# A change to a kernel

A Trainium2 kernel in raw Bass. Each change is traced through the code before it is run; then its result is given, and at the end why.

## The kernel

This version passes the check below. Parts that the changes do not touch are left out, as marked.

~~~python
from contextlib import ExitStack, nullcontext
import concourse.bass as bass
from concourse import mybir
P = 128
D = 1024
KC = D // P
HALF = 512
BATCHES = 4
SEQ = 1024
TILES = BATCHES * SEQ // P
TPB = SEQ // P
BODY = 2 * TPB
# ... lines 13 to 27 left out
def dense_phase(nc, kind, io, wall, ident):
    low_rank = kind in "BD"
    project = kind == "B"
    rank = io["rank"] if low_rank else 0
    with ExitStack() as ctx:
        def sb(name, shape, dt=F32):
            return ctx.enter_context(nc.sbuf_tensor(f"{kind}_{name}", shape, dt))
        def psum(name, shape):
            return ctx.enter_context(nc.psum_tensor(f"{kind}_{name}", shape, F32))
        def sem(name):
            return ctx.enter_context(nc.semaphore(f"{kind}_{name}"))
# ... lines 39 to 42 left out
        stats = sb("stats", [P, 2, 2, 6])
        mean_var = sb("mean_var", [P, 2, 2])
        var_eps = sb("var_eps", [P, 2])
        rstd = sb("rstd", [P, 2])
        shift = sb("shift", [P, 2])
        minus_half = sb("minus_half", [P, 1])
# ... lines 49 to 57 stand in the diff
            ps_x = psum("ps_x", [P, D])
            ps_w = psum("ps_w", [P, HALF])
        if project:
            y_hi = sb("y_hi", [P, KC, 2 * P], F32R)
            y_lo = sb("y_lo", [P, KC, 2 * P], F32R)
            h_out = sb("h_out", [P, 2, 2 * P])
# ... lines 64 to 72 left out
        mv_ready = sem("mv_ready")
        ve_ready = sem("ve_ready")
        rstd_ready = sem("rstd_ready")
        shift_ready = sem("shift_ready")
        normed = sem("normed")
# ... lines 78 to 88 stand in the diff
        w_diag = sem("w_diag")
        w_product = sem("w_product")
        w_summed = sem("w_summed")
        w_hi_ready = sem("w_hi_ready")
        w_lo_ready = sem("w_lo_ready")
# ... lines 94 to 97 left out
        h_evacuated = sem("h_evacuated")
        h_stored = [sem(f"h_stored{s}") for s in range(2)]
        def steps(eng, step):
            with eng.Fori(0, TILES // BODY) as turn:
                for j in range(BODY):
# ... lines 103 to 115 stand in the diff
            def load_x(t):
                if low_rank:
                    sp.wait_ge(x_turned, t)
                else:
# ... lines 120 to 152 stand in the diff
            steps(sp, step)
        @block.tensor
        def _(pe):
            def turn_x(t):
                pe.wait_ge(x_loaded, 16 * (t + 1))
# ... lines 158 to 162 left out
            def product(t, j, par, h):
# ... lines 164 to 167 left out
                cols = slice(h * HALF, (h + 1) * HALF)
                s = j % 2
                for k in range(KC):
                    pe.matmul(ps_out[h][:], x_hi[:, s, k], wall[:, par, 0, k, cols], start=(k == 0), stop=False)
                    pe.matmul(ps_out[h][:], x_hi[:, s, k], wall[:, par, 1, k, cols], start=False, stop=False)
# ... lines 173 to 189 stand in the diff
                pe.wait_ge(y_lo_ready, t + 1)
                for k in range(KC):
                    last = pe.transpose(ps_y[:, k * P:(k + 1) * P], row[:, j % 2, k * P:(k + 1) * P], ident[:])
                last.then_inc(y_turned, 1)
            def project_pair(pair):
                pe.wait_ge(y_hi_ready, 2 * pair + 3)
                pe.wait_ge(y_lo_ready, 2 * pair + 3)
                pe.wait_ge(h_evacuated, pair + 1)
                for k in range(KC):
                    pe.matmul(ps_h[:], io["win_hi"][:, k], y_hi[:, k], start=(k == 0), stop=False)
                    pe.matmul(ps_h[:], io["win_hi"][:, k], y_lo[:, k], start=False, stop=False)
                    last = pe.matmul(ps_h[:], io["win_lo"][:, k], y_hi[:, k], start=False, stop=(k == KC - 1))
# ... lines 202 to 210 stand in the diff
                if low_rank:
                    guard, now = only_in(pe, 0, j == BODY - 1, turn)
# ... lines 213 to 229 stand in the diff
                        turn_y(BODY * now + j - 1, j + 1)
            steps(pe, step)
            if project:
                turn_y(TILES - 1, 1)
                project_pair(TILES // 2 - 1)
        @block.scalar
        def _(act):
            def split_x(t, j):
                if low_rank:
                    act.wait_ge(x_turned, t + 1)
                else:
                    act.wait_ge(x_loaded, 16 * (t + 1))
                if not (isinstance(t, int) and t < 2):
                    act.wait_ge(mm_done, 2 * (t - 1))
# ... lines 244 to 262 stand in the diff
                act.wait_ge(stored[j % 2], 16 * (TPB * turn + j // 2))
                act.activation(row[:, j % 2, h * HALF:(h + 1) * HALF], ps_out[h][:], ACT.Identity)\
                   .then_inc(evacuated[h], 1)
            def normalise(t, j):
                s = j % 2
                act.wait_ge(shift_ready, t + 1)
                act.activation(row[:, s], row[:, s], ACT.Identity, bias=shift[:, s:s + 1],
                               scale=rstd[:, s:s + 1]).then_inc(normed, 1)
                act.wait_ge(normed, t + 1)
                act.dma_start(io["out"][t], row[:, s]).then_inc(stored[s], 16)
            def split_y(t, j):
                act.wait_ge(y_turned, t + 1)
                act.activation(y_hi[:, :, (j % 2) * P:(j % 2 + 1) * P],
                               ps_y[:].rearrange("p (k t) -> p k t", k=KC), ACT.Identity)\
                   .then_inc(y_hi_ready, 1)
            def evacuate_h(turn, j):
                q = (j - 3) // 2
                slot = q % 2
                pair = TPB * turn + q
                act.wait_ge(h_done, pair + 1)
                act.wait_ge(h_stored[slot], 16 * (TPB // 2 * turn + q // 2 + 1))
                act.activation(h_out[:, slot], ps_h[:], ACT.Identity, bias=io["bin"][:]).then_inc(h_evacuated, 1)
                act.wait_ge(h_evacuated, pair + 2)
                act.dma_start(io["h"][:, bass.ds(2 * P * pair, 2 * P)] if not isinstance(pair, int)
                              else io["h"][:, 2 * P * pair:2 * P * (pair + 1)], h_out[:, slot])\
# ... lines 288 to 319 stand in the diff
                        split_y(BODY * now + j - 1, j + 1)
                if not low_rank:
                    evacuate(turn, j, 1)
            steps(act, step)
            normalise(TILES - 1, 1)
# ... lines 325 to 332 left out
        def _(dve):
# ... lines 334 to 338 left out
                nc.vector.memset(stats[:, 0, 0, 4:5], 0.0).then_inc(h_stored[1], 16)
            def split_x(t, j):
                dve.wait_ge(hi_ready, t + 1)
                src = ps_x if low_rank else x_in
                s = j % 2
# ... lines 344 to 376 stand in the diff
                s = j % 2
                cols = slice(h * HALF, (h + 1) * HALF)
                if low_rank:
                    dve.wait_ge(mm_done, 2 * t + h + 1)
                    dve.wait_ge(stored[s], 16 * (TPB * turn + j // 2))
                    dve.tensor_tensor(row[:, s, cols], ps_out[h][:], bias[:, cols], ALU.add)\
                       .then_inc(evacuated[h], 1)
                dve.wait_ge(evacuated[h], t + 1)
                dve.bn_stats(stats[:, s, h], row[:, s, cols]).then_inc(stats_ready, 1)
            def aggregate(t, j):
                s = j % 2
                due = dve.compute_val(2 * t + 2)
                dve.wait_ge(const_ready, 1)
                dve.wait_ge(stats_ready, due)
                dve.bn_aggr(mean_var[:, s], stats[:, s].rearrange("p a b -> p (a b)")).then_inc(mv_ready, 1)
            def split_y(t, j):
                dve.wait_ge(y_hi_ready, t + 2)
                cols = slice((j % 2) * P, (j % 2 + 1) * P)
                dve.tensor_tensor(y_lo[:, :, cols], ps_y[:].rearrange("p (k t) -> p k t", k=KC),
# ... lines 396 to 408 stand in the diff
                    guard, now = only_in(dve, 1, True, turn)
                    with guard:
                        half_stats(now - 1, BODY - 1, 1)
                        aggregate(BODY * now - 1, 1)
                else:
                    half_stats(turn, j - 1, 1)
                    aggregate(t - 1, j - 1)
# ... lines 416 to 432 stand in the diff
                        split_y(BODY * now + j - 1, j + 1)
            steps(dve, step)
            half_stats(TILES // BODY - 1, BODY - 1, 1)
            aggregate(TILES - 1, 1)
            if project:
                split_y(TILES - 1, 1)
        @block.gpsimd
        def _(pool):
            pool.memset(minus_half[:], -0.5).then_inc(const_ready, 1)
            pool.wait_ge(const_ready, 1)
            with pool.Fori(0, TILES // 2) as pair:
                for s in range(2):
                    t = 2 * pair + s
                    due = pool.compute_val(t + 1)
                    pool.wait_ge(const_ready, 1)
                    pool.wait_ge(mv_ready, due)
                    pool.tensor_scalar(var_eps[:, s:s + 1], mean_var[:, s, 1:2], EPS, 1.0, ALU.add, ALU.mult)\
# ... lines 450 to 455 left out
                    pool.tensor_scalar(shift[:, s:s + 1], mean_var[:, s, 0:1], rstd[:, s:s + 1], -1.0,
                                       ALU.mult, ALU.mult).then_inc(shift_ready, 1)
def setup_phase(nc, io, wall, ident, persist):
    with ExitStack() as ctx:
        def sb(name, shape, dt=F32):
            return ctx.enter_context(nc.sbuf_tensor(f"S_{name}", shape, dt))
        def sem(name):
            return ctx.enter_context(nc.semaphore(f"S_{name}"))
        NB = D // 32
        w_in = sb("w_in", [P, 2, D])
# ... lines 466 to 481 left out
        w_loaded = [sem(f"w_loaded{s}") for s in range(2)]
# ... lines 483 to 499 left out
        def _(sp):
            for k in range(KC):
# ... lines 502 to 506 left out
                sp.dma_start(m_in[:, s], io["mask_t"][k]).then_inc(m_loaded[s], 16)
                sp.dma_start(w_in[:, s], io["w0_t"][k]).then_inc(w_loaded[s], 16)
        @block.scalar
        def _(act):
            act.dma_start(win_in[:], io["win_t"]).then_inc(small_loaded, 16)
            act.dma_start(bias_in[:], io["bias_stack"]).then_inc(small_loaded, 16)
            act.dma_start(starts[:], io["starts"].partition_broadcast(48)).then_inc(small_loaded, 16)
            for k in range(KC):
                s = k % 2
                act.wait_ge(diag_ready, k + 1)
                act.activation(wall[:, 1, 0, k], w_in[:, s], ACT.Identity).then_inc(hi_ready, 1)
            act.wait_ge(win_ready, 1)
            act.activation(persist["win_hi"][:].rearrange("p k d -> p (k d)"),
                           win_in[:].rearrange("p k d -> p (k d)"), ACT.Identity).then_inc(win_hi_ready, 1)
        @block.gpsimd
        def _(pool):
# ... lines 523 to 535 left out
            for k in range(KC):
                s = k % 2
                pool.wait_ge(on_ready, k + 1)
                pool.wait_ge(w_loaded[s], 16 * (k // 2 + 1))
                w = w_in[:, s].rearrange("p (n c) -> p n c", n=NB)
                pool.tensor_tensor(w, w, block_on[:, s].unsqueeze(2).broadcast_to([P, NB, 32]), ALU.mult)\
                    .then_inc(masked, 1)
        @block.tensor
        def _(pe):
# ... lines 545 to 555 left out
        def _(dve):
            def block_sums(k):
# ... lines 558 to 561 left out
                dve.tensor_reduce(block_sum[:, s], m_in[:, s].rearrange("p (n c) -> p n c", n=NB), AX, ALU.add)\
# ... lines 563 to 569 left out
            def finish(k):
# ... lines 571 to 573 left out
                diag = w_in[:, s, k * P:(k + 1) * P]
                dve.tensor_tensor(diag, diag, ident[:], ALU.add).then_inc(diag_ready, 1)
                dve.wait_ge(hi_ready, k + 1)
                dve.tensor_tensor(wall[:, 1, 1, k], w_in[:, s], wall[:, 1, 0, k].bitcast(F32), ALU.subtract)\
# ... lines 578 to 592 left out
            after(dve.tensor_reduce(win_mean[:], win_in[:], AX, ALU.add))
            after(dve.tensor_scalar(win_mean[:], win_mean[:], 1.0 / P, None, ALU.mult))
            dve.tensor_tensor(win_in[:], win_in[:], win_mean[:].unsqueeze(2).broadcast_to([P, KC, P]), ALU.subtract)\
               .then_inc(win_ready, 1)
            dve.tensor_scalar(centre[:], ident[:], -1.0 / P, None, ALU.add).then_inc(centre_ready, 1)
            for b in range(BATCHES):
                after(dve.tensor_scalar(below[:, b], starts[:], float(b), None, ALU.is_le))
            after(dve.tensor_reduce(count[:], below[:], AX, ALU.add))
            after(dve.tensor_tensor(adapter[:, 0:1], adapter[:, 0:1], adapter[:, 1:2], ALU.add))
            after(dve.tensor_scalar(adapter[:, 0:1], adapter[:, 0:1], 2.0, None, ALU.add))
            after(dve.memset(persist["coef"][:48, BATCHES:BATCHES + 1], 0.0))
            after(dve.tensor_scalar(persist["coef"][:48, 0:BATCHES], count[:], adapter[:, 0:1], None, ALU.is_equal))
# ... lines 605 to 607 left out
            after(dve.tensor_tensor(persist["win_lo"][:], win_in[:], persist["win_hi"][:].bitcast(F32), ALU.subtract))
VECS = ["phz_re", "phz_im", "lc_re", "lc_im", "sc_lin", "ln1_w", "ln1_b", "ln2_w", "ln2_b"]
LEVELS = 10
def prepare_phase(nc, io, ident, m):
    with ExitStack() as ctx:
        def sb(name, shape, dt=F32):
            return ctx.enter_context(nc.sbuf_tensor(f"T_{name}", shape, dt))
        def sem(name):
            return ctx.enter_context(nc.semaphore(f"T_{name}"))
# ... lines 617 to 653 left out
        def _(sp):
            sp.dma_start(vec[:], io["vec"]).then_inc(loaded, 16)
            sp.dma_start(m["w1"][:], io["mlp1_t"]).then_inc(loaded, 16)
            sp.dma_start(m["w2"][:], io["mlp2_t"]).then_inc(loaded, 16)
            sp.dma_start(m["b1"][:], io["mlp_b1"]).then_inc(loaded, 16)
            sp.dma_start(lnl[:], io["lnl"]).then_inc(loaded, 16)
            sp.dma_start(m["wout"][:], io["wout_t"]).then_inc(loaded, 16)
            sp.dma_start(bout[:], io["bout"]).then_inc(row_loaded, 16)
        @block.gpsimd
        def _(pool):
# ... lines 664 to 668 left out
        def _(act):
# ... lines 670 to 672 left out
            act.activation(m["wout_hi"][:], m["wout"][:], ACT.Identity).then_inc(wout_hi_ready, 1)
            act.wait_ge(row_ready, 2)
            act.activation(m["row_hi"][:], brow[:], ACT.Identity).then_inc(row_hi_ready, 1)
        @block.tensor
        def _(pe):
# ... lines 678 to 688 left out
        def _(dve):
# ... lines 690 to 699 left out
            mark(dve.tensor_tensor(sq_re[:], v("phz_re"), v("phz_re"), ALU.mult))
            after(dve.tensor_tensor(sq_im[:], v("phz_im"), v("phz_im"), ALU.mult))
            after(dve.tensor_tensor(r2[:], sq_re[:], sq_im[:], ALU.add))
            dve.tensor_scalar(r2_safe[:], r2[:], 1e-37, None, ALU.max).then_inc(r2_ready, 1)
            after(dve.tensor_scalar(is_zero[:], r2[:], 1e-30, None, ALU.is_le))
            after(dve.tensor_scalar(fix[:], is_zero[:], -1.0, 1.0, ALU.mult, ALU.add))
            dve.wait_ge(r_inv_ready, 1)
            dve.tensor_tensor(radius[:], r2[:], r_inv[:], ALU.mult).then_inc(radius_ready, 1)
            dve.wait_ge(radius_ready, 1)
            after(dve.tensor_tensor(r_inv[:], r_inv[:], fix[:], ALU.mult))
            after(dve.tensor_tensor(sq_re[:], v("phz_re"), r_inv[:], ALU.mult))
# ... lines 711 to 758 left out
            dve.tensor_scalar(m["wout"][:], m["wout"][:], lnl[:, 0:1], None, ALU.mult).then_inc(wout_ready, 1)
            for h in range(2):
                cols = slice(h * HALF, (h + 1) * HALF)
                dve.tensor_tensor(brow[:, cols], ps_row[h][:], bout[:, cols], ALU.add).then_inc(row_ready, 1)
# ... lines 763 to 776 left out
def small_model_phase(nc, io, ident, m):
    with ExitStack() as ctx:
        def sb(name, shape, dt=F32):
            return ctx.enter_context(nc.sbuf_tensor(f"M_{name}", shape, dt))
        def psum(name):
            return ctx.enter_context(nc.psum_tensor(f"M_{name}", [P, HALF], F32))
        def sem(name):
            return ctx.enter_context(nc.semaphore(f"M_{name}"))
# ... lines 785 to 840 left out
        w_hi_ready, w_lo_ready = sem("w_hi_ready"), sem("w_lo_ready")
# ... lines 842 to 860 left out
        def first(n, count):
            return isinstance(n, int) and n < count
        block = ctx.enter_context(nc.Block())
        @block.sync
        def _(sp):
            sp.dma_start(h[:], io["h"]).then_inc(h_loaded, 16)
        @block.tensor
        def _(pe):
# ... lines 869 to 878 left out
            def hidden(q):
                def part(n, layer, place):
                    if q == 0:
                        pe.wait_ge(z2_hi_ready, n + 1)
                        pe.wait_ge(z2_lo_ready, n + 1)
                        if place == 0:
                            pe.wait_ge(w_hi_ready, 2 * n + 2 * UNITS)
                            pe.wait_ge(w_lo_ready, 2 * n + 2 * UNITS)
                    if q >= 2 or not first(n, 1):
                        pe.wait_ge(g_ready, FCH * n + q - 1)
                    s = place % 2
                    cols = slice(q * P, (q + 1) * P)
                    bank = ps_f[q % 2]
                    pe.matmul(bank[:], w1_hi[:, cols], z2_hi[:, s], start=True, stop=False)
                    pe.matmul(bank[:], w1_hi[:, cols], z2_lo[:, s], start=False, stop=False)
                    pe.matmul(bank[:], w1_lo[:, cols], z2_hi[:, s], start=False, stop=True).then_inc(f_done, 1)
                return part
            def back(q):
                def part(n, layer, place):
                    pe.wait_ge(g_hi_ready, FCH * n + q + 1)
                    pe.wait_ge(g_lo_ready, FCH * n + q + 1)
                    if q == 0:
                        pe.wait_ge(h_ready, n + UNITS)
                    s = q % 2
                    cols = slice(q * P, (q + 1) * P)
                    pe.matmul(ps_o[:], w2_hi[:, cols], g_hi[:, s], start=(q == 0), stop=False)
                    pe.matmul(ps_o[:], w2_hi[:, cols], g_lo[:, s], start=False, stop=False)
                    pe.matmul(ps_o[:], w2_lo[:, cols], g_hi[:, s], start=False, stop=(q == FCH - 1))\
                      .then_inc(o_done, 1)
# ... lines 908 to 929 left out
        def _(act):
            def split_y(n, layer, place):
                act.wait_ge(mixed, n)
                if place == 0:
                    src = m["mix"][:, layer] if isinstance(layer, int) else \
                        m["mix"][:, bass.ds(layer, 1)].rearrange("p a d -> p (a d)")
                    act.activation(mix_hi[:], src, ACT.Identity).then_inc(mix_hi_ready, UNITS)
                act.wait_ge(y_ready, n + 1)
                act.activation(y_hi[:], y[:], ACT.Identity).then_inc(y_hi_ready, 1)
# ... lines 939 to 946 left out
            def split_weights(n, layer, place):
                if place == 0:
                    act.wait_ge(o_done, FCH * n)
                    for w, w_hi in ((m["w1"], w1_hi), (m["w2_flat"], w2_hi)):
                        src = w[:, layer] if isinstance(layer, int) else \
                            w[:, bass.ds(layer, 1)].rearrange("p a d -> p (a d)")
                        act.activation(w_hi[:], src, ACT.Identity).then_inc(w_hi_ready, UNITS)
            def silu_hidden(q):
                def part(n, layer, place):
                    if q >= 2 or not first(n, 1):
                        act.wait_ge(g_lo_ready, FCH * n + q - 1)
                    due = act.compute_val(FCH * n + q + 1)
                    act.wait_ge(consts, 2)
                    act.wait_ge(f_done, due)
                    b1 = m["b1"][:, :, q]
                    act.activation(g[:, q % 2], ps_f[q % 2][:], ACT.Silu, bias=of_layer(b1, layer))\
                       .then_inc(g_ready, 1)
                return part
            def split_g(q):
                def part(n, layer, place):
                    act.wait_ge(g_ready, FCH * n + q + 1)
                    if q >= 2 or not first(n, 1):
                        act.wait_ge(o_done, FCH * n + q - 1)
                    act.activation(g_hi[:, q % 2], g[:, q % 2], ACT.Identity).then_inc(g_hi_ready, 1)
                return part
            def silu_x(n, layer, place):
                due, free = act.compute_val(n + 1), act.compute_val(n)
                act.wait_ge(consts, 2)
                act.wait_ge(z1_ready, due)
                act.wait_ge(x_cos_ready, free)
                act.wait_ge(x_sin_ready, free)
                act.activation(x[:], z1[:], ACT.Silu, bias=of_layer(vec[:, VECS.index("ln1_b")], layer),
                               scale=of_layer(vec[:, VECS.index("ln1_w")], layer)).then_inc(x_ready, 1)
            def split_z2(n, layer, place):
# ... lines 981 to 983 left out
                act.activation(z2_hi[:, place % 2], z2[:], ACT.Identity).then_inc(z2_hi_ready, 1)
# ... lines 985 to 988 left out
        def _(dve):
# ... lines 990 to 992 left out
            def split_y(n, layer, place):
# ... lines 994 to 1000 left out
                dve.tensor_tensor(y_lo[:], y[:], y_hi[:].bitcast(F32), ALU.subtract).then_inc(y_lo_ready, 1)
            def add_mixed(n, layer, place):
                dve.wait_ge(mixed, n + 1)
                dve.tensor_tensor(h[:, tokens(place)], ps_mix[:], h[:, tokens(place)], ALU.add).then_inc(h_mid, 1)
            def take_var1(n, layer, place):
                dve.wait_ge(v1_done, n + 1)
                dve.wait_ge(rstd1_ready, n)
                dve.tensor_scalar(var1[:], ps_v1[:, 0:4], EPS, None, ALU.add).then_inc(var1_ready, 1)
            def take_var2(n, layer, place):
                dve.wait_ge(v2_done, n + 1)
                dve.wait_ge(rstd2_ready, n)
                dve.tensor_scalar(var2[:], ps_v2[:, 0:4], EPS, None, ALU.add).then_inc(var2_ready, 1)
            def scan(i):
                def part(n, layer, place):
                    s = place % 2
                    dve.wait_ge((x_cos_ready, x_sin_ready)[i], n + 1)
                    dve.wait_ge(u_ready, 2 * n)
                    if i == 1 and not first(n, 2):
                        dve.wait_ge(y_sin_ready, n - 1)
                    first_state = of_layer(vec[:, VECS.index(("lc_re", "lc_im")[i])], layer) if s == 0 else \
                        u[:, 0, i, HALF - 1:HALF]
                    dve.tensor_tensor_scan(u[:, s, i], of_layer(m["rho"], layer).broadcast_to([P, HALF]),
                                           (x_cos, x_sin)[i][:], first_state, ALU.mult, ALU.add)\
                       .then_inc(u_ready, 1)
                return part
            def rotate_back(n, layer, place):
# ... lines 1027 to 1029 left out
                dve.tensor_tensor(y_cos[:], u[:, s, 0], rotation(m, 0, layer, s), ALU.mult).then_inc(y_cos_ready, 1)
            def scale1(n, layer, place):
                dve.wait_ge(spread1, n + 1)
                dve.wait_ge(x_ready, n)
                dve.tensor_tensor(z1[:], ps_r1[:], h[:, tokens(place)], ALU.mult).then_inc(z1_ready, 1)
            def scale2(n, layer, place):
# ... lines 1036 to 1038 left out
                dve.tensor_tensor(z2[:], ps_r2[:], h[:, tokens(place)], ALU.mult).then_inc(z2_ready, 1)
            def split_weights(n, layer, place):
                if place == 0:
                    for i, (w, w_hi, w_lo) in enumerate(((m["w1"], w1_hi, w1_lo), (m["w2_flat"], w2_hi, w2_lo))):
                        src = w[:, layer] if isinstance(layer, int) else \
                            w[:, bass.ds(layer, 1)].rearrange("p a d -> p (a d)")
                        dve.wait_ge(w_hi_ready, 2 * n + UNITS * (i + 1))
                        dve.tensor_tensor(w_lo[:], src, w_hi[:].bitcast(F32), ALU.subtract)\
                           .then_inc(w_lo_ready, UNITS)
            def split_g(q):
                def part(n, layer, place):
                    dve.wait_ge(g_hi_ready, FCH * n + q + 1)
                    dve.tensor_tensor(g_lo[:, q % 2], g[:, q % 2], g_hi[:, q % 2].bitcast(F32), ALU.subtract)\
                       .then_inc(g_lo_ready, 1)
# ... lines 1053 to 1058 left out
            def add_hidden(n, layer, place):
                dve.wait_ge(o_done, FCH * (n + 1))
                dve.wait_ge(h_mid, n + 1)
                dve.scalar_tensor_tensor(h[:, tokens(place)], ps_o[:], of_layer(m["b2"], layer),
                                         h[:, tokens(place)], ALU.add, ALU.add).then_inc(h_ready, 1)
# ... lines 1064 to 1068 left out
        def _(pool):
            pool.memset(minus_half[:], -0.5).then_inc(consts, 1)
            pool.wait_ge(consts, 2)
            def rotate(i):
                def part(n, layer, place):
                    if i == 0:
                        due, free = pool.compute_val(n + 1), pool.compute_val(2 * n)
                        pool.wait_ge(consts, 2)
                        pool.wait_ge(x_ready, due)
                        pool.wait_ge(u_ready, free)
                    pool.tensor_tensor((x_cos, x_sin)[i][:], x[:], rotation(m, i, layer, place % 2), ALU.mult)\
                        .then_inc((x_cos_ready, x_sin_ready)[i], 1)
# ... lines 1081 to 1096 left out
            def real_part(n, layer, place):
# ... lines 1098 to 1100 left out
                pool.tensor_tensor(y[:], y_cos[:], y_sin[:], ALU.add).then_inc(y_ready, 1)
            run(pool, [("E", root2), ("C", rotate(0)), ("C", rotate(1)), ("A", root1), ("C", rotate_back),
                       ("C", real_part)])
def rotation(m, i, layer, half):
    cols = slice(half * HALF, (half + 1) * HALF)
# ... lines 1106 to 1108 left out
def readout_phase(nc, io, ident, m, q):
    TPU = HALF // P
    with ExitStack() as ctx:
        def sb(name, shape, dt=F32):
            return ctx.enter_context(nc.sbuf_tensor(f"C_{name}", shape, dt))
        def psum(name, shape):
            return ctx.enter_context(nc.psum_tensor(f"C_{name}", shape, F32))
        def sem(name):
            return ctx.enter_context(nc.semaphore(f"C_{name}"))
# ... lines 1118 to 1175 left out
        def _(sp):
            def step(batch, j):
                t = TPB * batch + j
                sp.wait_ge(added, 2 * t + 2)
                sp.dma_start(x_in[:, j % 2], io["x"][t]).then_inc(x_loaded[j % 2], 16)
# ... lines 1181 to 1183 left out
        def _(pe):
# ... lines 1185 to 1191 left out
            def product(t, j, i):
# ... lines 1193 to 1195 left out
                cols = slice(i * HALF, (i + 1) * HALF)
# ... lines 1197 to 1201 left out
                pe.matmul(bank[:], m["ones"][:], m["row_lo"][:, cols], start=False, stop=True).then_inc(mm_done, 1)
            def reduce_total(batch):
                pe.wait_ge(totalled, (TPB - 1) * (batch + 1))
# ... lines 1205 to 1228 left out
        def _(act):
# ... lines 1230 to 1233 left out
            def split_z(n, slot):
# ... lines 1235 to 1237 left out
                act.activation(z_hi[:, slot], z[:], ACT.Identity).then_inc(z_hi_ready, 1)
            def normalise(batch, j):
                s = j % 2
                act.wait_ge(shift_ready, TPB * batch + j + 1)
                act.activation(row[:, s], row[:, s], ACT.Identity, bias=shift[:, s:s + 1],
                               scale=rstd[:, s:s + 1]).then_inc(normed, 1)
                act.wait_ge(normed, TPB * batch + j + 1)
                act.dma_start(io["out"][TPB * batch + j], row[:, s]).then_inc(stored[s], 16)
# ... lines 1246 to 1258 left out
        def _(dve):
            dve.memset(mean_col[:], 1.0 / P).then_inc(consts, 1)
            dve.memset(start[:], 0.0).then_inc(added, 4)
            def take_var(n, slot):
                dve.wait_ge(var_done, n + 1)
                dve.tensor_scalar(var[:], ps_var[:], EPS, None, ALU.add).then_inc(var_ready, 1)
            def scale(n, slot):
# ... lines 1266 to 1268 left out
                dve.tensor_tensor(z[:], ps_z[:], tokens, ALU.mult).then_inc(z_ready, 1)
# ... lines 1270 to 1273 left out
            def half(batch, j, i):
                t = TPB * batch + j
                s = j % 2
                cols = slice(i * HALF, (i + 1) * HALF)
                if i == 0:
                    dve.wait_ge(x_loaded[s], 16 * (TPB // 2 * batch + j // 2 + 1))
                    dve.wait_ge(stored[s], 16 * (TPB // 2 * batch + j // 2))
                dve.wait_ge(mm_done, 2 * t + i + 1)
                dve.tensor_tensor(row[:, s, cols], ps_out[s][i][:], x_in[:, s, cols], ALU.add).then_inc(added, 1)
                dve.wait_ge(added, 2 * t + i + 5)
                dve.bn_stats(stats[:, s, i], row[:, s, cols]).then_inc(stats_ready, 1)
# ... lines 1285 to 1289 left out
            def add_up(batch, j):
# ... lines 1291 to 1293 left out
                dve.wait_ge(normed, TPB * batch + j + 1)
                if j == 1:
                    dve.wait_ge(q_done, batch)
                    dve.tensor_scalar(total[:], row[:, s], routed[:, 0:1], None, ALU.mult).then_inc(totalled, 1)
                    return
                dve.wait_ge(totalled, (TPB - 1) * batch + j - 1)
# ... lines 1300 to 1302 left out
                else:
                    dve.tensor_tensor(total[:], row[:, s], total[:], ALU.add).then_inc(totalled, 1)
# ... lines 1305 to 1330 left out
        def _(pool):
# ... lines 1332 to 1362 left out
def router_phase(nc, io, ident, q, coef):
    with ExitStack() as ctx:
        def sb(name, shape, dt=F32):
            return ctx.enter_context(nc.sbuf_tensor(f"R_{name}", shape, dt))
        def sem(name):
            return ctx.enter_context(nc.semaphore(f"R_{name}"))
# ... lines 1369 to 1386 left out
        def _(sp):
# ... lines 1388 to 1390 left out
        def _(pe):
# ... lines 1392 to 1399 left out
        def _(act):
# ... lines 1401 to 1403 left out
        def _(dve):
# ... lines 1405 to 1423 left out
def recycle_phase(nc, numbers):
    block = nc.Block()
    with block:
        @block.gpsimd
        def _(pool):
            pool.sem_clear(range(min(numbers), max(numbers) + 1))
def build(nc, a, out):
# ... lines 1431 to 1437 left out
    with ExitStack() as ctx:
        def sb(name, shape, dt=F32):
            return ctx.enter_context(nc.sbuf_tensor(name, shape, dt))
        ident = sb("ident", [P, P])
        coef = sb("coef", [P, BATCHES + 1])
        bias_c = sb("bias_c", [P, LAYERS + 1])
        with ExitStack() as first:
            win_hi = first.enter_context(nc.sbuf_tensor("win_hi", [P, KC, P], F32R))
            win_lo = first.enter_context(nc.sbuf_tensor("win_lo", [P, KC, P], F32R))
            wall = first.enter_context(nc.sbuf_tensor("wall", [P, 2, 2, KC, D], F32R))
# ... lines 1448 to 1455 left out
        with ExitStack() as second:
            def sb1(name, shape, dt=F32):
                return second.enter_context(nc.sbuf_tensor(name, shape, dt))
# ... lines 1459 to 1463 left out
            with ExitStack() as small:
                def sb2(name, shape, dt=F32):
                    return small.enter_context(nc.sbuf_tensor(name, shape, dt))
# ... lines 1467 to 1475 left out
        with ExitStack() as third:
            wall = third.enter_context(nc.sbuf_tensor("wall_d", [P, 2, 2, KC, D], F32R))
# ... lines 1478 to 1519 left out
~~~

## The check

Each version is built for the chip and then run in the instruction-level simulator with its race detector on. The run must end, and the outputs must be finite and agree with the reference within bounds. A version can fail by a data race, a semaphore race, a deadlock, NaN or inf, wrong values, a read of memory that it has not written, or a refusal by the build. The simulator fills memory that was never written with NaN and refuses most reads of bytes that still belong to an earlier tile.

## Change 1, to the kernel above

~~~diff
--- before.py
+++ after.py
@@ -49,9 +49,10 @@
         ps_out = [psum(f"ps_out{h}", [P, HALF]) for h in range(2)]
         if low_rank:
             bias = sb("bias", [P, D])
-            a_in = sb("a_in", [rank, P])
-            a_hi = sb("a_hi", [rank, P], F32R)
-            a_lo = sb("a_lo", [rank, P], F32R)
+            a_in = sb("a_in", [rank, 2, P])
+            a_hi = sb("a_hi", [rank, 2, P], F32R)
+            a_lo = sb("a_lo", [rank, 2, P], F32R)
+            b_in = sb("b_in", [rank, D])
             b_hi = sb("b_hi", [rank, D], F32R)
             b_lo = sb("b_lo", [rank, D], F32R)
             w_in = sb("w_in", [P, 2, HALF])
@@ -78,11 +79,10 @@
         stored = [sem(f"stored{s}") for s in range(2)]
         const_ready = sem("const_ready")
         bias_loaded = sem("bias_loaded")
-        a_loaded = sem("a_loaded")
+        a_loaded = [sem(f"a_loaded{o}") for o in range(2)]
         a_hi_ready = sem("a_hi_ready")
         a_lo_ready = sem("a_lo_ready")
         bt_loaded = sem("bt_loaded")
-        bs_scaled = sem("bs_scaled")
         b_hi_ready = sem("b_hi_ready")
         b_lo_ready = sem("b_lo_ready")
         w_loaded = [sem(f"w_loaded{o}") for o in range(2)]
@@ -103,13 +103,19 @@
                     step(turn, j)
         def only_in(eng, which, guarded, turn):
             return (eng.If(turn < 1 if which == 0 else turn > 0), which) if guarded else (nullcontext(), turn)
-        def unit(batch, k, o):
-            return 2 * KC * batch + 2 * k + o
-        def weights_next(eng, turn, j, part):
+        PARTS = 2 * KC
+        def place(u):
+            k, o = u % KC, u // KC
+            return k, slice(o * HALF, (o + 1) * HALF), o == k * P // HALF
+        def weights_next(eng, turn, j, i, part):
             if low_rank:
                 guard, now = only_in(eng, 0, j >= TPB, turn)
                 with guard:
-                    part(2 * now + j // TPB + 1, (j // TPB + 1) % 2, j % TPB)
+                    part(2 * now + j // TPB + 1, (j // TPB + 1) % 2, 2 * (j % TPB) + i)
+        def weights_first(eng, turn, j, parts):
+            if low_rank and j == 0:
+                with eng.If(turn < 1):
+                    parts()
         block = ctx.enter_context(nc.Block())
         @block.sync
         def _(sp):
@@ -120,33 +126,28 @@
                     sp.wait_ge(hi_ready, t)
                     sp.wait_ge(lo_ready, t)
                 sp.dma_start(x_in[:], io["x"][t]).then_inc(x_loaded, 16)
-            def load_b(batch):
-                for o in range(2):
-                    sp.wait_ge(w_hi_ready, 2 * KC * batch)
-                    sp.wait_ge(w_lo_ready, 2 * KC * batch)
-                    sp.dma_start(w_in[:rank, o], io["b_t"][:, o * HALF:(o + 1) * HALF]).then_inc(bt_loaded, 16)
-            def load_w(batch, par, k):
-                if k == 0:
-                    load_b(batch)
-                sp.wait_ge(a_hi_ready, KC * batch + k)
-                sp.wait_ge(a_lo_ready, KC * batch + k)
-                sp.dma_start(a_in[:], io["a"][:, k * P:(k + 1) * P]).then_inc(a_loaded, 16)
-                if k == 0:
-                    sp.wait_ge(b_hi_ready, 2 * batch + 2)
-                    sp.wait_ge(b_lo_ready, 2 * batch + 2)
-                for o in range(2):
-                    if k > 0:
-                        sp.wait_ge(w_hi_ready, unit(batch, k - 1, o) + 1)
-                        sp.wait_ge(w_lo_ready, unit(batch, k - 1, o) + 1)
-                    sp.dma_start(w_in[:, o], io["w"][k][:, o * HALF:(o + 1) * HALF]).then_inc(w_loaded[o], 16)
+            def load_part(batch, par, u):
+                n = PARTS * batch + u
+                k, cols, _ = place(u)
+                if not (isinstance(batch, int) and n < 2):
+                    sp.wait_ge(a_hi_ready, n - 1)
+                    sp.wait_ge(a_lo_ready, n - 1)
+                sp.dma_start(a_in[:, u % 2], io["a"][:, k * P:(k + 1) * P]).then_inc(a_loaded[u % 2], 16)
+                if not (isinstance(batch, int) and n < 2):
+                    sp.wait_ge(w_hi_ready, n - 1)
+                    sp.wait_ge(w_lo_ready, n - 1)
+                sp.dma_start(w_in[:, u % 2], io["w"][k][:, cols]).then_inc(w_loaded[u % 2], 16)
             load_x(0)
             if low_rank:
+                sp.dma_start(b_in[:], io["b_t"]).then_inc(bt_loaded, 16)
+                for u in range(KC):
+                    load_part(0, 0, u)
                 sp.dma_start(bias[:], io["bias"].partition_broadcast(P)).then_inc(bias_loaded, 16)
-                for k in range(KC):
-                    load_w(0, 0, k)
             load_x(1)
             def step(turn, j):
-                weights_next(sp, turn, j, load_w)
+                weights_first(sp, turn, j, lambda: [load_part(0, 0, u) for u in range(KC, PARTS)])
+                for i in range(2):
+                    weights_next(sp, turn, j, i, load_part)
                 guard, now = only_in(sp, 0, j >= BODY - 2, turn)
                 with guard:
                     load_x(BODY * now + j + 2)
@@ -173,17 +174,19 @@
                     last = pe.matmul(ps_out[h][:], x_lo[:, s, k], wall[:, par, 0, k, cols],
                                      start=False, stop=(k == KC - 1))
                 last.then_inc(mm_done, 1)
-            def weight_part(batch, k, o):
-                n = unit(batch, k, o)
-                pe.wait_ge(a_hi_ready, KC * batch + k + 1)
-                pe.wait_ge(a_lo_ready, KC * batch + k + 1)
-                pe.wait_ge(b_hi_ready, 2 * batch + 2)
-                pe.wait_ge(b_lo_ready, 2 * batch + 2)
+            def weight_part(batch, par, u):
+                n = PARTS * batch + u
+                pe.wait_ge(a_hi_ready, n + 1)
+                pe.wait_ge(a_lo_ready, n + 1)
+                if u == 0:
+                    pe.wait_ge(b_hi_ready, 2 * batch + 2)
+                    pe.wait_ge(b_lo_ready, 2 * batch + 2)
                 pe.wait_ge(w_summed, n)
-                cols = slice(o * HALF, (o + 1) * HALF)
-                pe.matmul(ps_w[:], a_hi[:], b_hi[:, cols], start=True, stop=False)
-                pe.matmul(ps_w[:], a_hi[:], b_lo[:, cols], start=False, stop=False)
-                pe.matmul(ps_w[:], a_lo[:], b_hi[:, cols], start=False, stop=True).then_inc(w_product, 1)
+                _, cols, _ = place(u)
+                s = u % 2
+                pe.matmul(ps_w[:], a_hi[:, s], b_hi[:, cols], start=True, stop=False)
+                pe.matmul(ps_w[:], a_hi[:, s], b_lo[:, cols], start=False, stop=False)
+                pe.matmul(ps_w[:], a_lo[:, s], b_hi[:, cols], start=False, stop=True).then_inc(w_product, 1)
             def turn_y(t, j):
                 pe.wait_ge(normed, t + 1)
                 pe.wait_ge(y_hi_ready, t + 1)
@@ -202,9 +205,8 @@
                 last.then_inc(h_done, 1)
             if low_rank:
                 turn_x(0)
-                for k in range(KC):
-                    for o in range(2):
-                        weight_part(0, k, o)
+                for u in range(KC):
+                    weight_part(0, 0, u)
             def step(turn, j):
                 t = BODY * turn + j
                 batch = 2 * turn + j // TPB
@@ -213,17 +215,21 @@
                     with guard:
                         turn_x(BODY * now + j + 1)
                     if j % TPB == 0:
-                        pe.wait_ge(w_hi_ready, 2 * KC * (batch + 1))
-                        pe.wait_ge(w_lo_ready, 2 * KC * (batch + 1))
+                        pe.wait_ge(w_hi_ready, PARTS * batch + KC)
+                        pe.wait_ge(w_lo_ready, PARTS * batch + KC)
                 par = (j // TPB) % 2 if low_rank else 1
                 product(t, j, par, 0)
                 if project and j % 2:
                     guard, now = only_in(pe, 1, j == 1, turn)
                     with guard:
                         project_pair(TPB * now + (j - 3) // 2)
-                weights_next(pe, turn, j, lambda batch, par, k: weight_part(batch, k, 0))
+                weights_first(pe, turn, j, lambda: [weight_part(0, 0, u) for u in range(KC, PARTS)])
+                if low_rank and j % TPB == 0:
+                    pe.wait_ge(w_hi_ready, PARTS * batch + PARTS)
+                    pe.wait_ge(w_lo_ready, PARTS * batch + PARTS)
+                weights_next(pe, turn, j, 0, weight_part)
                 product(t, j, par, 1)
-                weights_next(pe, turn, j, lambda batch, par, k: weight_part(batch, k, 1))
+                weights_next(pe, turn, j, 1, weight_part)
                 if project:
                     guard, now = only_in(pe, 1, j == 0, turn)
                     with guard:
@@ -244,19 +250,27 @@
                 src = ps_x if low_rank else x_in
                 act.activation(x_hi[:, j % 2].rearrange("p k t -> p (k t)"), src[:], ACT.Identity)\
                    .then_inc(hi_ready, 1)
-            def split_a(batch, k):
-                act.wait_ge(a_loaded, 16 * (KC * batch + k + 1))
-                act.wait_ge(w_product, unit(batch, k, 0))
-                act.activation(a_hi[:], a_in[:], ACT.Identity).then_inc(a_hi_ready, 1)
+            def split_a(batch, par, u):
+                n = PARTS * batch + u
+                act.wait_ge(a_loaded[u % 2], 16 * (KC * batch + u // 2 + 1))
+                if not (isinstance(batch, int) and n < 2):
+                    act.wait_ge(w_product, n - 1)
+                act.activation(a_hi[:, u % 2], a_in[:, u % 2], ACT.Identity).then_inc(a_hi_ready, 1)
+                if u == 0:
+                    split_b(batch)
             def split_b(batch):
                 for o in range(2):
-                    act.wait_ge(bs_scaled, 2 * batch + o + 1)
-                    act.activation(b_hi[:, o * HALF:(o + 1) * HALF], w_in[:rank, o], ACT.Identity)\
-                       .then_inc(b_hi_ready, 1)
-            def weight_hi(batch, par, k, o):
-                act.wait_ge(w_summed, unit(batch, k, o) + 1)
-                act.activation(wall[:, par, 0, k, o * HALF:(o + 1) * HALF], w_in[:, o], ACT.Identity)\
-                   .then_inc(w_hi_ready, 1)
+                    free = act.compute_val(PARTS * batch)
+                    act.wait_ge(bt_loaded, 16)
+                    act.wait_ge(w_product, free)
+                    coef = io["coef"][:, batch:batch + 1] if isinstance(batch, int)\
+                        else io["coef"][:, bass.ds(batch, 1)]
+                    act.activation(b_hi[:, o * HALF:(o + 1) * HALF], b_in[:, o * HALF:(o + 1) * HALF],
+                                   ACT.Identity, scale=coef).then_inc(b_hi_ready, 1)
+            def weight_hi(batch, par, u):
+                k, cols, _ = place(u)
+                act.wait_ge(w_summed, PARTS * batch + u + 1)
+                act.activation(wall[:, par, 0, k, cols], w_in[:, u % 2], ACT.Identity).then_inc(w_hi_ready, 1)
             def evacuate(turn, j, h):
                 t = BODY * turn + j
                 act.wait_ge(mm_done, 2 * t + h + 1)
@@ -288,32 +302,32 @@
                    .then_inc(h_stored[slot], 16)
             split_x(0, 0)
             if low_rank:
-                split_b(0)
-                for k in range(KC):
-                    split_a(0, k)
-                    for o in range(2):
-                        weight_hi(0, 0, k, o)
+                for u in range(KC):
+                    split_a(0, 0, u)
+                    weight_hi(0, 0, u)
+            def second_half():
+                for u in range(KC, PARTS):
+                    split_a(0, 0, u)
+                    weight_hi(0, 0, u)
             def step(turn, j):
                 t = BODY * turn + j
                 guard, now = only_in(act, 0, j == BODY - 1, turn)
                 with guard:
                     split_x(BODY * now + j + 1, j + 1)
+                weights_first(act, turn, j, second_half)
+                weights_next(act, turn, j, 0, split_a)
+                weights_next(act, turn, j, 1, split_a)
                 guard, now = only_in(act, 1, j == 0, turn)
                 with guard:
                     normalise(BODY * now + j - 1, j + 1)
-                def first(batch, par, k):
-                    if k == 0:
-                        split_b(batch)
-                    split_a(batch, k)
-                    weight_hi(batch, par, k, 0)
-                weights_next(act, turn, j, first)
+                weights_next(act, turn, j, 0, weight_hi)
                 if not low_rank:
                     evacuate(turn, j, 0)
                 if project and j % 2:
                     guard, now = only_in(act, 1, j == 1, turn)
                     with guard:
                         evacuate_h(now, j)
-                weights_next(act, turn, j, lambda batch, par, k: weight_hi(batch, par, k, 1))
+                weights_next(act, turn, j, 1, weight_hi)
                 if project:
                     guard, now = only_in(act, 1, j == 0, turn)
                     with guard:
@@ -344,33 +358,34 @@
                 dve.tensor_tensor(x_lo[:, s].rearrange("p k t -> p (k t)"), src[:],
                                   x_hi[:, s].rearrange("p k t -> p (k t)").bitcast(F32), ALU.subtract)\
                    .then_inc(lo_ready, 1)
-            def split_a(batch, k):
-                dve.wait_ge(a_hi_ready, KC * batch + k + 1)
-                dve.tensor_tensor(a_lo[:], a_in[:], a_hi[:].bitcast(F32), ALU.subtract).then_inc(a_lo_ready, 1)
-            def scale_b(batch):
+            def split_a(batch, par, u):
+                dve.wait_ge(a_hi_ready, PARTS * batch + u + 1)
+                dve.tensor_tensor(a_lo[:, u % 2], a_in[:, u % 2], a_hi[:, u % 2].bitcast(F32), ALU.subtract)\
+                   .then_inc(a_lo_ready, 1)
+                if u == 0:
+                    split_b(batch)
+            def split_b(batch):
                 for o in range(2):
-                    dve.wait_ge(bt_loaded, 32 * (batch + 1))
+                    cols = slice(o * HALF, (o + 1) * HALF)
+                    dve.wait_ge(b_hi_ready, 2 * batch + o + 1)
                     coef = io["coef"][:, batch:batch + 1] if isinstance(batch, int)\
                         else io["coef"][:, bass.ds(batch, 1)]
-                    dve.tensor_scalar(w_in[:rank, o], w_in[:rank, o], coef, None, ALU.mult).then_inc(bs_scaled, 1)
-                for o in range(2):
-                    dve.wait_ge(b_hi_ready, 2 * batch + o + 1)
-                    dve.tensor_tensor(b_lo[:, o * HALF:(o + 1) * HALF], w_in[:rank, o],
-                                      b_hi[:, o * HALF:(o + 1) * HALF].bitcast(F32), ALU.subtract)\
-                       .then_inc(b_lo_ready, 1)
-            def weight_sum(batch, k, o):
-                n = unit(batch, k, o)
-                dve.wait_ge(w_loaded[o], 16 * (KC * batch + k + 1))
-                if o == k * P // HALF:
-                    diag = w_in[:, o, k * P - o * HALF:(k + 1) * P - o * HALF]
+                    dve.scalar_tensor_tensor(b_lo[:, cols], b_in[:, cols], coef, b_hi[:, cols].bitcast(F32),
+                                             ALU.mult, ALU.subtract).then_inc(b_lo_ready, 1)
+            def weight_sum(batch, par, u):
+                k, cols, diagonal = place(u)
+                s = u % 2
+                dve.wait_ge(w_loaded[s], 16 * (KC * batch + u // 2 + 1))
+                if diagonal:
+                    diag = w_in[:, s, k * P - cols.start:(k + 1) * P - cols.start]
                     dve.tensor_tensor(diag, diag, ident[:], ALU.add).then_inc(w_diag, 1)
                     dve.wait_ge(w_diag, KC * batch + k + 1)
-                dve.wait_ge(w_product, n + 1)
-                dve.tensor_tensor(w_in[:, o], ps_w[:], w_in[:, o], ALU.add).then_inc(w_summed, 1)
-            def weight_lo(batch, par, k, o):
-                dve.wait_ge(w_hi_ready, unit(batch, k, o) + 1)
-                cols = slice(o * HALF, (o + 1) * HALF)
-                dve.tensor_tensor(wall[:, par, 1, k, cols], w_in[:, o], wall[:, par, 0, k, cols].bitcast(F32),
+                dve.wait_ge(w_product, PARTS * batch + u + 1)
+                dve.tensor_tensor(w_in[:, s], ps_w[:], w_in[:, s], ALU.add).then_inc(w_summed, 1)
+            def weight_lo(batch, par, u):
+                k, cols, _ = place(u)
+                dve.wait_ge(w_hi_ready, PARTS * batch + u + 1)
+                dve.tensor_tensor(wall[:, par, 1, k, cols], w_in[:, u % 2], wall[:, par, 0, k, cols].bitcast(F32),
                                   ALU.subtract).then_inc(w_lo_ready, 1)
             def half_stats(turn, j, h):
                 t = BODY * turn + j
@@ -396,13 +411,16 @@
                                   y_hi[:, :, cols].bitcast(F32), ALU.subtract).then_inc(y_lo_ready, 1)
             split_x(0, 0)
             if low_rank:
+                for u in range(KC):
+                    split_a(0, 0, u)
+                    weight_sum(0, 0, u)
+                    weight_lo(0, 0, u)
                 dve.wait_ge(bias_loaded, 16)
-                scale_b(0)
-                for k in range(KC):
-                    split_a(0, k)
-                    for o in range(2):
-                        weight_sum(0, k, o)
-                        weight_lo(0, 0, k, o)
+            def second_half():
+                for u in range(KC, PARTS):
+                    split_a(0, 0, u)
+                    weight_sum(0, 0, u)
+                    weight_lo(0, 0, u)
             def step(turn, j):
                 t = BODY * turn + j
                 if j == 0:
@@ -416,17 +434,13 @@
                 guard, now = only_in(dve, 0, j == BODY - 1, turn)
                 with guard:
                     split_x(BODY * now + j + 1, j + 1)
-                def first(batch, par, k):
-                    if k == 0:
-                        scale_b(batch)
-                    split_a(batch, k)
-                weights_next(dve, turn, j, first)
+                weights_first(dve, turn, j, second_half)
+                weights_next(dve, turn, j, 0, split_a)
+                weights_next(dve, turn, j, 1, split_a)
                 half_stats(turn, j, 0)
-                def second(batch, par, k):
-                    for o in range(2):
-                        weight_sum(batch, k, o)
-                        weight_lo(batch, par, k, o)
-                weights_next(dve, turn, j, second)
+                for i in range(2):
+                    weights_next(dve, turn, j, i, weight_sum)
+                    weights_next(dve, turn, j, i, weight_lo)
                 if project:
                     guard, now = only_in(dve, 1, j == 0, turn)
                     with guard:
~~~

### Trace

1. The diff, hunk by hunk.
   - Buffers: `a_in`, `a_hi`, `a_lo` become `[rank, 2, P]`; new `b_in [rank, D]`.
   - Semaphores: `a_loaded` becomes a pair, `bs_scaled` goes.
   - Helpers: `unit` gives way to `PARTS = 16`, `place(u)`, `weights_next(..., i, part)` and `weights_first`.
   - SP: `load_b`/`load_w` become `load_part`; `b_t` is loaded once.
   - PE: `weight_part` by `u`; waits at batch starts split into +KC and +PARTS; the second half of batch 0 moves into step 0.
   - ACT: `split_a`, `split_b` (now scaling by `coef`) and `weight_hi` are reindexed; `split_a` precedes `normalise`.
   - DVE: `split_a`, `split_b` (`scalar_tensor_tensor`), `weight_sum`, `weight_lo`; `bias_loaded` wait moved after the prologue.

2. Space, phase B, in bytes. `wall` is 131072, `win_hi`/`win_lo` 8192, `ident` 512. From their uses, `x_in` is 4096, `x_hi`/`x_lo` 16384 and `row` 8192. `bias` is 4096, the three `a` buffers 3072, the three `b` buffers 12288, `w_in` 4096, `y_hi`/`y_lo` 16384, `h_out` 2048. The sum is 210432, and `stats` and the other small ones add a few hundred. The Trainium skill's SBUF page gives about 208 KiB usable, 212992 bytes, so about 2 KiB remains. Some declarations are left out; the printed uses fit. PSUM is untouched, and the semaphore count is equal (+1, -1).

3. Which weights does `place` cover? u = 0..7 gives k = 0..7 with o = 0, and u = 8..15 gives o = 1. `product(0, 0, par, 0)` reads columns 0:512 after `PARTS * batch + KC` = 8 on both `w_hi_ready` and `w_lo_ready`, which are exactly those units. `product` with h = 1 follows `PARTS * batch + PARTS` = 16. At j = 8, batch 1 needs 24 and then 32; steps 0..7 produced units 16..31. Covered.

4. Diagonal count. `o == k * P // HALF` holds for u = 0..3 (k 0..3) and u = 12..15 (k 4..7), so diagonals occur in k order and `w_diag >= KC * batch + k + 1` matches. For k = 4 the slice starts at 512 - 512 = 0. Correct columns.

5. Is an `a` slot overwritten early? `load_part` for n = 2 waits `a_hi_ready` and `a_lo_ready` at 1, so both readers of load 0 are done. `split_a` for n = 2 waits `w_product >= 1`, the product that read slot 0; that product itself waited for `a_lo_ready` 1, so DVE's read of old `a_hi` is also over. DVE writes `a_lo` after `a_hi_ready` 3, which follows that ACT wait. Middle trip n = 17: thresholds 16, meaning unit 15, same slot 1. Last n = 63: 62, unit 61. The skip for n < 2 applies only to integer batch 0, and integer batch 2 gives n >= 32. Closed.

6. Load counts. Each slot takes eight loads per batch. u = 0 of batch 1 waits `a_loaded[0]` at 16 * 9 = 144, the ninth load; u = 15 waits `a_loaded[1]` at 256, the sixteenth. Could two DMAs on one semaphore fill a count between them? Load n needs the consumer of load n - 2 to have finished, so one is in flight per semaphore. `w_loaded[s]` has the same form, guarded by `w_hi_ready` and `w_lo_ready` at n - 1, both readers of the `w_in` slot.

7. The removed `load_b` staged `b_t` in `w_in[:rank]`, with waits on `w_hi_ready` and `w_lo_ready`. Who writes `b_in` now? One SP DMA before the loop, and ACT waits `bt_loaded` 16 before its first read. DVE reads `b_in` after `b_hi_ready >= 2 * batch + o + 1`, which inherits that wait. Nothing writes `b_in` again. For batch 1, `b_hi` is rewritten after `w_product >= 16`, when every batch 0 product has completed; `b_lo` is written after the new `b_hi_ready`, hence also after them. PE waits 4 on both at u = 0 and runs in order afterwards. No open edge.

8. Values and operands. `b_hi` is `b_in * coef` rounded, `b_lo` is `b_in * coef - b_hi`: the former split. The scalar expression for `coef` is the one the removed `tensor_scalar` used on `rank` partitions. The ScalarE page says scale may be a per-partition pointer. The DVE instruction has two SBUF inputs and a pointer, all starting at partition 0, so the different-quadrant hazard does not arise. Legal.

9. Does the prologue hang? SP loads x(0), `b_in`, then units 0..7; load 7 needs `w_hi_ready` 6. ACT alternates `split_a(u)`, `weight_hi(u)`; DVE does `split_a`, `weight_sum`, `weight_lo`; PE does `turn_x(0)` and the parts. Unit 0: a_hi 1, b_hi 2, a_lo 1, b_lo 2, product 1, sum 1, w_hi 1, w_lo 1. Each depends only on earlier items. The bias DMA comes after load 7, and DVE waits for it only after its prologue, so moving that wait is necessary and sufficient here.

10. Step 0, turn 0. PE runs `turn_x(1)`, half 0, parts 8..15, waits 16/16, then unit 16, half 1, unit 17. ACT runs `split_x(1)`, units 8..15, `split_a(16)` with `split_b(1)` on w_product 16, `split_a(17)` on 16, then `weight_hi(16)`, `weight_hi(17)`. DVE runs units 8..15 and the `a` splits before `half_stats(0, 0)`. PE needs nothing from that `half_stats` to finish parts 8..15. SP's unit 17 needs w_hi 16 and w_lo 16, met by the second half. `load_x(2)` follows and is needed at step 1. No cycle.

11. Middle step t = 3, units n = 22 and 23. SP needs thresholds 21 and 22, from step 2. ACT's `split_a(23)` needs w_product 22, unit 21, from step 2. Can moving `split_a` ahead of `normalise(2)` block? DVE's statistics for tile 2 precede its own `split_a` calls, so `shift_ready` does not depend on the later item. `weight_hi(22)` waits for sum 23, whose product follows PE half 0. DVE `weight_sum(23)` waits for PE half 1; the statistics of half 1 come at step 4. Left-out waits of `product` are not changed. At turn 1, j >= 8 skips weights on all four engines alike.

12. Is `wall` overwritten while read? At step 8, unit 32 writes parity 0, last read by `product` of tile 7. `weight_hi` waits `w_summed` 33, which follows `w_product` 33, issued on PE after that product; the TensorE page says matmuls complete in program order. `weight_lo` follows `w_hi_ready`. In step 0, units 8..15 write columns 512:1024 while half 0 reads 0:512. `ps_w` stays one bank, guarded by `w_summed >= n`. Disjoint or ordered.

13. Weighing: no step produced a fault. The riskiest new access is the write of batch 0's second half during step 0, closed by `pe.wait_ge(w_hi_ready, PARTS * batch + PARTS)` and its `w_lo_ready` twin before half 1. The remaining doubt is the tight SBUF sum and the left-out lines. The forecast is that the version passes.

Verdict before the run: it passes the check (chance of passing: 85 in 100).

### Result

The version passed the check.

## Why change 1 passed

A near version failed with a semaphore race:

~~~text
SemaphoreRace: Activation (I-4673) waits for semaphore $174 B_a_loaded >= 16, which can be met by SP (I-2146) (incremented it to 16) and also by SP (I-2148) (incremented it to 32): on hardware the wait may pass after either.
~~~

From that version to this one:

~~~diff
--- before.py
+++ after.py
@@ -80,5 +80,5 @@
         const_ready = sem("const_ready")
         bias_loaded = sem("bias_loaded")
-        a_loaded = sem("a_loaded")
+        a_loaded = [sem(f"a_loaded{o}") for o in range(2)]
         a_hi_ready = sem("a_hi_ready")
         a_lo_ready = sem("a_lo_ready")
@@ -133,5 +133,5 @@
                     sp.wait_ge(a_hi_ready, n - 1)
                     sp.wait_ge(a_lo_ready, n - 1)
-                sp.dma_start(a_in[:, u % 2], io["a"][:, k * P:(k + 1) * P]).then_inc(a_loaded, 16)
+                sp.dma_start(a_in[:, u % 2], io["a"][:, k * P:(k + 1) * P]).then_inc(a_loaded[u % 2], 16)
                 if not (isinstance(batch, int) and n < 2):
                     sp.wait_ge(w_hi_ready, n - 1)
@@ -253,5 +253,5 @@
             def split_a(batch, par, u):
                 n = PARTS * batch + u
-                act.wait_ge(a_loaded, 16 * (n + 1))
+                act.wait_ge(a_loaded[u % 2], 16 * (KC * batch + u // 2 + 1))
                 if not (isinstance(batch, int) and n < 2):
                     act.wait_ge(w_product, n - 1)
@@ -303,5 +303,4 @@
             split_x(0, 0)
             if low_rank:
-                split_b(0)
                 for u in range(KC):
                     split_a(0, 0, u)
~~~

The riskiest point is that two `a_in` loads are now in flight together. `load_part` skips its waits for n < 2, and later ones wait only for `n - 1`. The version stays right because each slot has its own counter: `then_inc(a_loaded[u % 2], 16)`, met by `act.wait_ge(a_loaded[u % 2], 16 * (KC * batch + u // 2 + 1))`. On one counter, load n is issued after `a_hi_ready` reaches n - 1. ACT raises that only after its own wait for load n - 2, so a single increment is outstanding per semaphore.

The near version counted both slots on one `a_loaded`, with a wait of `16 * (n + 1)`. The message shows I-2146 raising it to 16 and I-2148 to 32, either able to meet ACT's `>= 16`. These are likely loads 0 and 1, whose completions nothing orders. The diff between the two versions also drops the `split_b(0)` ahead of ACT's prologue loop; the message does not concern that line.

The rule comes from the message and the DMA skill page: when two DMAs in flight share one semaphore, completions of the later one can fill the earlier one's count, so each in-flight slot needs its own where a wait counts only one of the two. The earlier passing kernel also had one `a_loaded`, but its single `a_in` was reloaded only after `sp.wait_ge(a_hi_ready, KC * batch + k)`, which kept one load in flight. Neither version's behaviour on a chip is shown (not run).

The trace in hindsight. The forecast was right. Step 6 decided it: it asks whether two DMAs on one semaphore could fill a count between them, and closes this with the n - 2 ordering and the right totals, 144 for the ninth load and 256 for the sixteenth. Step 5 supplies the guards. Step 2 relied partly on left-out declarations, inferring shapes from uses for its 210432 bytes; step 11 relied on left-out waits of `product`. The pass settles, for the build and simulator, that the space fits and that moving the `bias_loaded` wait causes no deadlock.

To carry over. When a DMA target goes from one slot to two and the reload guard is loosened to allow two loads in flight, check that each slot has its own completion semaphore and that the wait counts only that slot's loads, or that each wait counts every load in flight on its semaphore.
